# A change to a kernel

A Trainium2 kernel in raw Bass. Each change is traced through the code before it is run; then its result is given, and at the end why.

## The inputs

From the reference program:

~~~python
kernel_name = 'mk_metaformer_d2_conv_nchw256_r4_e6bd26'
~~~

The reference program's inputs, by name, type and shape:

~~~text
x: float32 [8, 64, 32, 32]
L0_conv_Wq: float32 [128, 64]
L0_conv_bq: float32 [128]
L0_conv_Wk: float32 [16, 64]
L0_conv_bk: float32 [16]
L0_conv_Wv: float32 [16, 64]
L0_conv_bv: float32 [16]
L0_conv_Wout: float32 [64, 128]
L0_conv_bout: float32 [64]
L0_ffn_Wr: float32 [64, 8]
L0_ffn_br: float32 [8]
L0_ffn_W1: float32 [8, 64, 128]
L0_ffn_b1: float32 [8, 128]
L0_ffn_W2: float32 [8, 128, 64]
L0_ffn_b2: float32 [8, 64]
L0_ffn_gamma: float32 [64]
L0_ffn_beta: float32 [64]
L1_conv_weight: float32 [64, 64, 3, 3]
L1_ffn_gate_w: float32 [64, 8]
L1_ffn_gate_b: float32 [8]
L1_ffn_W1: float32 [8, 64, 128]
L1_ffn_b1: float32 [8, 128]
L1_ffn_W2: float32 [8, 128, 64]
L1_ffn_b2: float32 [8, 64]
~~~

## The kernel

This version passes the check below. Parts that the changes do not touch are left out, as marked.

~~~python
from contextlib import ExitStack
import numpy as np
import concourse.bass as bass
from concourse import mybir
F32 = mybir.dt.float32
F32R = mybir.dt.float32r
I32 = mybir.dt.int32
ALU = mybir.AluOpType
ACT = mybir.ActivationFunctionType
X = mybir.AxisListType.X
B, C, H, W = 8, 64, 32, 32
S = H * W
P = 128
# ... lines 14 to 16 left out
E, F = 8, 128
UNITS = 4 * PAIRS
UT_ = 2
HALF = S // 2
TAPS = 9
CAPACITY = float(-(-B * S * 5 // (4 * E)))
LN_C_EPS, LN_T_EPS = 1e-6, 1e-5
K_ID, K_CEN, K_IC, K_HEAD, K_REV, K_PAIR, K_HL = 0, 128, 256, 512, 520, 528, 530
# ... lines 25 to 30 stand in the diff
    def done(self, instruction):
        instruction.then_inc(self.sem, 1)
        self.n += 1
    def wait(self):
        self.eng.wait_ge(self.sem, self.base + self.n)
def ge(eng, sem, value):
    if not isinstance(value, int) or value > 0:
        eng.wait_ge(sem, value)
RING = (("f", 0, 0), ("f", 1, 0), ("f", 2, 0), ("a", 0, 2), ("f", 3, 0), ("f", 4, 0), ("a", 1, 2), ("f", 5, 0), ("f", 6, 0),
        ("f", 7, 0))
def turns():
    n = {}
    for b in range(-2, B):
        for layer, k, ahead in RING:
            if 0 <= b + ahead < B:
                n[layer, k, b + ahead] = len(n)
# ... lines 47 to 53 stand in the diff
        "a_vT1+1 f_output6-1 b_conv0+1 b_conv1+1 a_hidden1+2 b_to_tokens+1 a_output+2 f_output7-1 a_z_turned+2 "
        "f_hidden5 f_hidden6 f_start f_output0 f_output1 f_output2 f_bias b_to_channels+1 f_hidden7 b_gates+1 f_hidden0+1 "
# ... lines 56 to 63 stand in the diff
        "a_square0+1 a_select+2 f_gelu5-1 b_channels f_gelu6-1 f_gelu7-1 b_exp a_square1+1 f_gelu0 f_gelu1 f_gelu2 "
        "a_hidden0+2 b_gates_out a_image0+1 a_image1+1 f_gelu3 b_scale+1 f_gelu4 a_hidden1+2 a_z_copy+2 b_square+1 "
        "f_result-1"
    ).split(),
)
ATTENTION_PLAN = dict(
    pool=(
        "rstd1_0 qnorm2-1 rstd1_1 rstd2_0-1 rstd2_1-1 qnorm3-1 qnorm0 qnorm1 rstd2_2-1 rstd2_3-1"
    ).split(),
    pe=(
        "attend3 kv_to_tokens+1 queries2+1 context+1 queries3+1 context_turned+1 q_to_channels0+1 centre0+2 "
        "context_out+1 u_to_channels1 q_to_channels1+1 centre1+2 residual0+1 attend0+1 residual1+1 attend1+1 "
        "set_fold+2 u_to_channels2 set_outputs+2 q_to_channels2+1 xn_to_channels0+2 xn_to_channels1+2 set_second-2 "
        "keys_values0+2 keys_values1+2 residual2+1 u_to_channels3 attend2+1 q_to_channels3+1 u_to_channels0+1 "
        "queries0+2 residual3+1 queries1+2"
    ).split(),
    vec=(
        "query_sum2-2 query_max3-2 sum_squares1_1-1 normalise1_0-1 sum_squares2_0-2 query_sum3-2 normalise1_1-1 "
        "sum_squares2_1-2 set_bo-1 normalise2_0-2 set_conv-2 normalise2_1-2 key_max-1 query_max0-1 set_layer1-2 "
        "query_max1-1 query_sum0-1 key_norm-1 query_sum1-1 pick_context-1 sum_squares2_2-2 set_fold+1 "
        "order_rows0+2 block_diagonal-1 sum_squares2_3-2 query_max2-1 sum_squares1_0 normalise2_2-2 order_rows1+2 "
        "normalise2_3-2"
    ).split(),
    act=(
        "query_exp1+1 tokens_kv+1 query_channels0+1 square1_0+2 query_exp2+1 outputs+1 query_channels1+1 "
        "square1_1+2 u_channels1 query_exp3+1 set_fold+2 residual0+1 u_channels2 residual1+1 query_channels2+1 "
        "channels1_0+2 channels1_1+2 set_outputs+2 set_second-2 keys_values0+2 u_channels3 keys_values1+2 "
        "residual2+1 query_channels3+1 key_exp+2 u_channels0+1 query_exp0+2 residual3+1"
    ).split(),
)
MOST_AHEAD = 2
def parts_of(plan):
    for token in plan:
        name = token.rstrip("0123456789").rstrip("+-") if "+" in token or "-" in token else token
        yield name, int(token[len(name):] or 0)
# ... lines 99 to 132 left out
def build(nc, x, consts, wqb, bq2, wkv, bkv, wout, bout2, wr, br, w1a, b1a, w2ta, b2ta, gammab, betab,
          wconv, wcs, gw, gbb, w1b, b1b, w2b, b2b, selb, out):
    ctx = ExitStack()
    with ctx:
        def sb(name, shape, dt=F32):
            return ctx.enter_context(nc.sbuf_tensor(name, shape, dt))
# ... lines 139 to 142 left out
        K = sb("K", [P, K_N])
        ident = K[:, K_ID:K_ID + P]
        cen = K[:, K_CEN:K_CEN + P]
        ic = K[:, K_IC:K_IC + 256]
# ... lines 147 to 180 left out
        GW = sb("GW", [P, 2, E])
        GBB = sb("GBB", [P, TILES, E])
        W1B = sb("W1B", [P, E, F])
        B1B = sb("B1B", [F, E])
        W2B = sb("W2B", [F, E, C])
        B2X = sb("B2X", [P, 4, P])
        GB = sb("GB", [P, E, S])
# ... lines 188 to 196 stand in the diff
        rstd1_ = sb("rstd1", [P, 2 * TILES])
        XNT = sb("XNT", [P, TILES, P])
        XN = sb("XN", [P, 2, S])
        KV = sb("KV", [C, S])
# ... lines 201 to 220 left out
        u8 = sb("u8", [P, E])
# ... lines 222 to 231 left out
        W1S = sb("W1S", [P, 2, F])
# ... lines 233 to 242 left out
        BOB = TA[0:C, 2:4, :].rearrange("p t c -> p (t c)")
# ... lines 244 to 263 left out
        SLOTS = [HB[:, k, :] for k in range(4)] + [XC[:, k, :] for k in range(2, 4)]
        HG = [[SLOTS[(E * b + e) % len(SLOTS)] for e in range(E)] for b in range(B)]
        ZC = QS[:, 1, :]
        OUT = W1stage[0:C, :, :].rearrange("p a n -> p (a n)")
        spread = nc.dram_tensor("spread", (B, E, S), F32).ap()
        ps = ctx.enter_context(nc.psum_tensor("ps", [P, 8, HALF], F32))
        s = {name: sem(name) for name in (
            "ld_const", "ld_x0", "ld_x1", "ld_x2", "ld_x3", "ld_att", "ld_ffn0", "ld_conv", "ld_ffn1", "memsets", "set_dve", "set_w2",
            "set_woc", "set_bo", "set_wocev", "set_w2ev", "set_b2ev", "set_fold", "set_folded",
# ... lines 273 to 275 left out
            "ss2", "var2", "rstd2", "u", "uT_ps", "uT",
            "router_dve", "router_pe", "router_act",
            "a_sel", "a_z_ps", "a_zc", "a_zT", "a_z", "a_sq", "a_ss", "a_var", "a_rstd", "a_zn", "a_zg", "a_t",
# ... lines 279 to 290 stand in the diff
        TURN = turns()
        def image(tile, b):
# ... lines 293 to 299 stand in the diff
            xp = x.rearrange("(q i) c n -> q (i c) n", i=2)
            sp.dma_start(K[:, :], consts).then_inc(s["ld_const"], 16)
            sp.dma_start(XR[:, 0, :], xp[0]).then_inc(s["ld_x0"], 16)
            for dst, src in ((WKV[:, :], wkv), (BKV[:, :], bkv), (WQB[:, :], wqb), (BQ2[:, :], bq2),
                             (WOUT[:, :], wout), (BOUT2[:, :], bout2), (BETA[:, :], betab)):
                sp.dma_start(dst, src).then_inc(s["ld_att"], 16)
            for p in range(1, PAIRS):
                for h in range(2):
                    sp.dma_start(XC[:, p, h * HALF:(h + 1) * HALF].rearrange("p (y x) -> p y x", x=W),
                                 xp[p].rearrange("p (y h x) -> p h y x", h=2, x=W)[:, h]).then_inc(s[f"ld_x{p}"], 16)
            for dst, src in ((WR[:, :], wr), (BR[:, :], br), (W1A[:, :, :], w1a), (B1A[:, :], b1a),
                             (W2TA[:, :, :], w2ta), (B2TA[:, :], b2ta), (GAMMA[:, :], gammab)):
                sp.dma_start(dst, src).then_inc(s["ld_ffn0"], 16)
            for dst, src in ((GWstage[:, :], gw), (GBB[:, :, :], gbb), (B1B[:, :], b1b),
                             (W1B[:, :, :], w1b), (W2B[:, :, :], w2b)):
                sp.dma_start(dst, src).then_inc(s["ld_ffn1"], 16)
            sp.wait_ge(s["memsets"], MEMSETS)
            for h in range(2):
                for j in range(4):
                    sp.dma_start(B2X[4 * h + j:E * TILES:TILES, j, h * C:(h + 1) * C], b2b[0:E, :]).then_inc(s["ld_ffn1"], 16)
            for dst, src, step, sig in ((WCstage, wconv, 0, "ld_conv"), (WCS, wcs, SET_SIGNS, "ld_conv")):
                ge(sp, s["set_dve"], step)
                sp.dma_start(dst, src).then_inc(s[sig], 16)
            def store(b):
                sp.wait_ge(s["f_out"], b + 1)
                sp.dma_start(out[b], OUT).then_inc(s["f_stored"], 16)
            for b in range(B):
                sp.wait_ge(s["b_cwt"], b + 1)
# ... lines 328 to 334 stand in the diff
            store(B - 1)
            sp.wait_ge(s["f_stored"], 16 * B)
# ... lines 337 to 343 stand in the diff
            def rstd(var, out_, n, k, var_sem, rstd_sem):
                pool.wait_ge(s[var_sem], k)
                pool.tensor_tensor(out_, var, pow_half[:, 0:n], ALU.pow).then_inc(s[rstd_sem], 1)
            def rstd1(h):
                def part(p, par):
                    cols = slice(h * TILES, (h + 1) * TILES)
                    rstd(var1[:, cols], rstd1_[:, cols], TILES, 2 * p + h + 1, "var1", "rstd1")
                return part
            def qnorm(g):
                def part(p, par):
                    n = 4 * p + g
                    pool.wait_ge(s["rqsum"], n + 1)
                    q = QS[:, n % 2, :].rearrange("p (g d) -> p g d", d=KD)
                    pool.tensor_tensor(q, q, rqsum[:, n % 2, :].unsqueeze(2).broadcast_to([P, 32, KD]), ALU.mult)\
                        .then_inc(s["qnorm"], 1)
                return part
            def rstd2_(g):
                def part(p, par):
                    n = 4 * p + g
                    rstd(var2[:, n % 2, :], rstd2[:, n % 2, :], 4, n + 1, "var2", "rstd2")
# ... lines 364 to 366 left out
                         + [(f"{name}{g}", part(g)) for g in range(4)
                            for name, part in (("qnorm", qnorm), ("rstd2_", rstd2_))])
            def a_rstd(k):
# ... lines 370 to 377 stand in the diff
            def centre(h):
                def part(p, par):
                    if p == 0:
                        pe.wait_ge(s["x"], h + 1)
                        pe.wait_ge(s["ld_const"], 16)
                    else:
                        pe.wait_ge(s[f"ld_x{p}"], 2 * 16)
                        pe.wait_ge(s[("bd", "m")[h]], p)
                    for t in range(4 * h, 4 * h + 4):
                        ins = mm(SA[:, t * P:(t + 1) * P], XC[:, p, t * P:(t + 1) * P], cen, start=True, stop=True)
                    ins.then_inc(s["centred"], 1)
                return part
            def xn_to_channels(h):
                def part(p, par):
                    pe.wait_ge(s["xn_tok"], 2 * p + h + 1)
                    for t in range(4 * h, 4 * h + 4):
                        ins = pe.transpose(SA[:, t * P:(t + 1) * P], XNT[:, t, :], ident)
                    ins.then_inc(s["xnT"], 1)
                return part
            def keys_values(h):
                def part(p, par):
                    pe.wait_ge(s["xn"], 2 * p + h + 1)
                    if p == 0:
                        pe.wait_ge(s["set_folded"], 2)
                    mm(ps[0:C, h, :], WKV[:, :], XN[:, p % 2, h * HALF:(h + 1) * HALF], start=True, stop=True)\
                        .then_inc(s["kv_ps"], 1)
                return part
            def kv_to_tokens(p, par):
# ... lines 406 to 409 left out
            def context(p, par):
# ... lines 411 to 414 left out
            def context_turned(p, par):
# ... lines 416 to 418 left out
            def context_out(p, par):
                pe.wait_ge(s["bd"], p + 1)
                if p == 0:
                    pe.wait_ge(s["set_wocev"], 1)
                    pe.wait_ge(s["set_dve"], SET_BO)
# ... lines 424 to 445 left out
                def part(p, par):
                    n = 4 * p + g
                    pe.wait_ge(s["qnorm"], n + 1)
                    if n >= 1:
                        pe.wait_ge(s["qT"], n)
                    for r in range(4):
                        ins = pe.transpose(ps[:, QT_BANK, r * P:(r + 1) * P], QS[:, n % 2, r * P:(r + 1) * P], ident)
                    ins.then_inc(s["qT_ps"], 1)
                return part
            def residual(g):
                def part(p, par):
                    n = 4 * p + g
                    a = ps[:, AT_BANK[n % 2], :]
                    if n == 0:
                        pe.wait_ge(s["set_folded"], 2)
                        pe.wait_ge(s["set_wocev"], 1)
                    if n >= 2:
# ... lines 463 to 469 stand in the diff
            def attend(g):
                def part(p, par):
                    n = 4 * p + g
                    a = ps[:, AT_BANK[n % 2], :]
                    pe.wait_ge(s["m"], p + 1)
                    pe.wait_ge(s["qT"], n + 1)
                    for r in range(4):
                        ins = mm(a[:, r * P:(r + 1) * P], QT[:, n % 2, r, :], M[:, p % 2, r % 2, :],
                                 start=False, stop=(r == 3), skip_group_check=True)
                    ins.then_inc(s["att"], 1)
                return part
            def u_to_channels(g):
# ... lines 482 to 495 stand in the diff
                pe.wait_ge(s["set_dve"], SET_FOLD)
                pe.wait_ge(s["ld_att"], LD_ATT)
                mm(ps[:, 5, 0:256], FOLD, WQB[:, :], start=True, stop=True)
                mm(ps[:, 5, 256:256 + C], FOLD, WKV[:, :], start=True, stop=True).then_inc(s["set_fold"], 1)
            def set_outputs(p, par):
                pe.wait_ge(s["ld_const"], 16)
                pe.wait_ge(s["ld_att"], LD_ATT)
                mm(ps[:, 6, 0:P], WOUT[:, :], ic[0:C, 0:P], start=True, stop=True).then_inc(s["set_woc"], 1)
                mm(ps[0:C, 7, 0:P], BOUT2[:, :], ic[0:C, 0:P], start=True, stop=True).then_inc(s["set_bo"], 1)
            def set_second(p, par):
# ... lines 506 to 510 left out
                mm(ps[0:E, Q_BANK[1], 0:C], B2TA[:, :], ic[0:C, C:P], start=True, stop=True).then_inc(s["set_w2"], 1)
# ... lines 512 to 536 left out
            def first_layer(layer, k, b, weights, tokens):
                n = TURN[layer, k, b]
                ge(pe, s["gelu"], n - 1)
                for c in range(2):
                    mm(ps[:, H_BANKS[n % 2][c], :], weights[half(c), :], tokens(half(c)),
                       start=True, stop=True).then_inc(s["h"], 1)
# ... lines 543 to 549 stand in the diff
                for k in range(2):
                    pe.wait_ge(s["a_sel"], 4 * b + 2 * k + 2)
                    pe.wait_ge(s["gelu"], TURN["a", k, b] + 1)
                    for c in range(2):
                        ins = mm(ps[c * C:(c + 1) * C, A_BANK, :], W2S[:, k, :], HA[:, k, c * HALF:(c + 1) * HALF],
                                 start=(k == 0), stop=(k == 1), skip_group_check=True)
                ins.then_inc(s["a_z_ps"], 1)
            def a_z_turned(b, par):
# ... lines 558 to 562 left out
                def part(b, par):
                    pe.wait_ge(s["a_vlo"], b + 1)
                    ge(pe, s["a_img"], 2 * b + h)
                    for j in range(4):
                        ins = pe.transpose(ps[:, A_BANK, j * P:(j + 1) * P].bitcast(F32R),
                                           VS[:, 2 * j + h].rearrange("p k c -> p (k c)"), ident_r[:, :])
                    ins.then_inc(s["a_vT"], 1)
# ... lines 570 to 584 left out
            def b_to_tokens(b, par):
# ... lines 586 to 589 left out
            def b_to_channels(b, par):
# ... lines 591 to 595 left out
            def b_gates(b, par):
# ... lines 597 to 601 left out
            def b_gates_turned(b, par):
                pe.wait_ge(s["b_top"], 16 * (b + 1))
                pe.transpose(ps[0:E * TILES, B_BANK, 0:P], CW[:, :], ident).then_inc(s["b_cwT"], 1)
# ... lines 605 to 607 left out
                def part(b, par):
                    if e == 0:
                        pe.wait_ge(s["b_et"], b + 1)
                    first_layer("f", e, b, W1B[:, e, :], lambda rows: ET[rows, par, :])
                return part
            def f_start(b, par):
                pe.wait_ge(s["b_t"], b + 1)
                ge(pe, s["f_out"], b - 1)
                for j in range(4):
                    ins = mm(acc(b)[:, j * P:(j + 1) * P], TF[:, par, j].rearrange("p h c -> p (h c)"), ident,
                             start=(j == 0), stop=False, is_transpose=True, skip_group_check=True)
                ins.then_inc(s["f_start"], 1)
            def f_bias(b, par):
                pe.wait_ge(s["b_cwt"], b + 1)
                for j in range(4):
                    ins = mm(acc(b)[:, j * P:(j + 1) * P], B2X[:, j, :], GT[:, par, :], start=False, stop=False,
                             skip_group_check=True)
# ... lines 625 to 631 stand in the diff
                    ins.then_inc(s["f_w2"], 1)
                return part
            pe.wait_ge(s["set_dve"], SET_F1)
            periods(PLAN["pe"], dict(
                [(f"f_hidden{e}", f_hidden(e)) for e in range(E)]
                    + [(f"a_hidden{k}", a_hidden(k)) for k in range(2)]
                    + [("a_output", a_output), ("a_z_turned", a_z_turned), ("a_vT0", a_vT(0)), ("a_vT1", a_vT(1)),
                       ("b_conv0", b_conv(0)), ("b_conv1", b_conv(1)), ("b_to_tokens", b_to_tokens), ("b_to_channels", b_to_channels),
# ... lines 640 to 643 left out
        def _(vec):
            vr = vec.tensor_reduce
            tt = vec.tensor_tensor
            st = steps_of(vec, s["set_dve"])
            def split(hi, lo, whole):
                st.done(vec.tensor_copy(hi, whole))
                st.wait()
                st.done(tt(lo, whole, f32(hi), ALU.subtract))
# ... lines 652 to 658 stand in the diff
                st.done(vec.tensor_scalar(other[:, :], row0[:, :], -1.0, 1.0, ALU.mult, ALU.add))
                st.done(tt(FOLD, ident, cen, ALU.subtract))
                st.wait()
                st.done(vec.scalar_tensor_tensor(FOLD, FOLD, row0_64[:, 0:1], ident, ALU.mult, ALU.add))
                assert st.n == SET_FOLD
            def set_bo(p, par):
                st.done(tt(row32[:, :], ident[:, 0:1], ident[:, 32:33], ALU.add))
                vec.wait_ge(s["set_bo"], 1)
                vec.wait_ge(s["ld_att"], LD_ATT)
                st.done(vec.tensor_copy(BOB[:, C:P], ps[0:C, 7, C:P]))
                st.wait()
                st.done(vec.scalar_tensor_tensor(BOB[:, 0:C], BETA[0:C, :], row32[0:C, 0:1], ps[0:C, 7, 0:C],
                                                 ALU.mult, ALU.add))
                st.wait()
                view = BOR.rearrange("p (k n) -> p k n", n=P)
                both = BOB.unsqueeze(1).broadcast_to([C, 2, P])
                st.done(vec.tensor_copy(view, both))
                st.wait()
                st.done(tt(view[32:C], both[32:C], f32(view[32:C]), ALU.subtract))
                assert st.n == SET_BO
            def set_conv(p, par):
# ... lines 680 to 686 stand in the diff
                vec.wait_ge(s["ld_conv"], 32)
                st.done(vr(CSCALE[:, :], WCS, X, ALU.add, apply_absolute_value=True))
                st.wait()
                st.done(vec.tensor_scalar(CSCALE[:, :], CSCALE[:, :], 1.0 / (C * TAPS), None, ALU.mult))
# ... lines 691 to 697 stand in the diff
            def variance(ss, var, eps, k, ss_sem, var_sem):
                vec.wait_ge(s[ss_sem], k)
                vec.tensor_scalar(var, ss, 1.0 / C, eps, ALU.mult, ALU.add).then_inc(s[var_sem], 1)
            def order_rows(h):
                def part(p, par):
                    if p > 0:
                        return
                    vec.wait_ge(s["ld_x0"], 16)
                    vec.tensor_copy(XC[:, p, h * HALF:(h + 1) * HALF].rearrange("p (y x) -> p y x", x=W),
                                    XR[:, p, :].rearrange("p (y h x) -> p h y x", h=2, x=W)[:, h])\
                        .then_inc(s["x"], 1)
                return part
            def sum_squares1(h):
                def part(p, par):
                    vec.wait_ge(s["sq1"], 2 * p + h + 1)
                    cols = slice(h * TILES, (h + 1) * TILES)
                    vr(ss1[:, cols], SQ1[:, 4 * h:4 * h + 4, :].rearrange("p t (b c) -> p (t b) c", b=2), X, ALU.add)\
                        .then_inc(s["ss1"], 1)
                    variance(ss1[:, cols], var1[:, cols], LN_C_EPS, 2 * p + h + 1, "ss1", "var1")
                return part
            def normalise1(h):
                def part(p, par):
                    vec.wait_ge(s["rstd1"], 2 * p + h + 1)
                    tt(XNT[:, 4 * h:4 * h + 4, :].rearrange("p t (b c) -> p (t b) c", b=2), tiles(ps[:, h, :]),
                       rstd1_[:, h * TILES:(h + 1) * TILES].unsqueeze(2).broadcast_to([P, TILES, C]), ALU.mult)\
                        .then_inc(s["xn_tok"], 1)
                return part
            def key_max(p, par):
                vec.wait_ge(s["kv"], 2 * p + 2)
                vr(nkmax[:, :], KV[0:32, :], X, ALU.max, negate=True).then_inc(s["kmax"], 1)
            def key_norm(p, par):
# ... lines 729 to 731 left out
                vec.tensor_scalar(r01[:, :], pairmask, rksum[:, 0:1], None, ALU.mult).then_inc(s["rk"], 1)
            def pick_context(p, par):
# ... lines 734 to 736 left out
                vec.tensor_scalar(Z[:, :, :], own[0], r01[:, 0:1], None, ALU.mult).then_inc(s["z"], 1)
# ... lines 738 to 740 left out
            def block_diagonal(p, par):
# ... lines 742 to 746 left out
            def query_max(g):
                def part(p, par):
# ... lines 749 to 752 left out
                    vr(qmax[:, :], q, X, ALU.max).then_inc(s["qmax"], 1)
# ... lines 754 to 760 left out
                def part(p, par):
                    n = 4 * p + g
                    vec.wait_ge(s["qexp"], n + 1)
                    ge(vec, s["rqsum"], n)
                    vr(qsum[:, :], QS[:, n % 2, :].rearrange("p (g d) -> p g d", d=KD), X, ALU.add)\
                        .then_inc(s["qsum"], 1)
                    vec.wait_ge(s["qsum"], n + 1)
                    vec.reciprocal(rqsum[:, n % 2, :], qsum[:, :]).then_inc(s["rqsum"], 1)
                return part
            def sum_squares2(g):
                def part(p, par):
                    n = 4 * p + g
                    vec.wait_ge(s["sq2"], n + 1)
                    vr(ss2[:, n % 2, :], SQ2[:, n % 2], X, ALU.add).then_inc(s["ss2"], 1)
                    variance(ss2[:, n % 2, :], var2[:, n % 2, :], LN_T_EPS, n + 1, "ss2", "var2")
                return part
            def normalise2(g):
                def part(p, par):
                    n, k = 4 * p + g, g % 2
                    a = ps[:, AT_BANK[k], :].rearrange("p (j b x c) -> p b j x c", j=UT_, b=2, x=2)
                    r = rstd2[:, k, :].rearrange("p (j b) -> p b j", b=2)
                    vec.wait_ge(s["rstd2"], n + 1)
                    vec.wait_ge(s["t_res"], n + 1)
                    tt(U[:, 2 * p:2 * p + 2, UT_ * g:UT_ * g + UT_, :], a[:, :, :, 1, :],
                       r.unsqueeze(3).broadcast_to([P, 2, UT_, C]), ALU.mult).then_inc(s["u"], 1)
                return part
            pair_periods("vec", [(f"{name}{h}", part(h)) for h in range(2) for name, part in (
                                     ("order_rows", order_rows), ("sum_squares1_", sum_squares1), ("normalise1_", normalise1))]
                         + [("key_max", key_max), ("key_norm", key_norm), ("pick_context", pick_context),
                            ("block_diagonal", block_diagonal), ("set_fold", set_fold), ("set_bo", set_bo),
                            ("set_conv", set_conv),
                            ("set_layer1", set_layer1)]
                         + [(f"{name}{g}", part(g)) for g in range(4) for name, part in (
                             ("query_max", query_max), ("query_sum", query_sum), ("sum_squares2_", sum_squares2),
# ... lines 795 to 801 stand in the diff
            def softmax(src, dst, m, a_step):
                rd.wait()
                rd.done(vr(RV[:, m], R[:, src, :], X, ALU.max, negate=True))
# ... lines 805 to 807 left out
                rd.done(vec.tensor_scalar(R[:, dst, :], R[:, dst, :], RV[:, m + 2], None, ALU.mult))
# ... lines 809 to 867 left out
            def a_sum(b, par):
                vec.wait_ge(s["a_zT"], b + 1)
                tt(by_pairs(ZA), paired(ps[:, A_BANK, :]), by_pairs(image(U, b)), ALU.add).then_inc(s["a_z"], 1)
            def a_sum_squares(k):
                def part(b, par):
                    vec.wait_ge(s["a_sq"], 2 * b + k + 1)
                    vr(ssA[:, :], SQA[:, :, :], X, ALU.add).then_inc(s["a_ss"], 1)
                    variance(ssA[:, :], varA[:, :], (LN_T_EPS, LN_C_EPS)[k], 2 * b + k + 1, "a_ss", "a_var")
                return part
            def a_zn(b, par):
                vec.wait_ge(s["a_rstd"], 2 * b + 1)
                tt(ZN[:, :, :], ZA[:, :, :], bcast(rstdA[:, :]), ALU.mult).then_inc(s["a_zn"], 1)
                vec.wait_ge(s["a_zn"], b + 1)
                tt(ZG, ZN, GAMMA[:, :].unsqueeze(1).broadcast_to([P, TILES, C]), ALU.mult).then_inc(s["a_zg"], 1)
            def a_residual(b, par):
                vec.wait_ge(s["a_zg"], b + 1)
                tt(TAS[par][:, :, :], image(T, b), ZG[:, :, :], ALU.add).then_inc(s["a_t"], 1)
            def a_centre(b, par):
                vec.wait_ge(s["a_t"], b + 1)
                vr(sumA[:, :], TAS[par][:, :, :], X, ALU.add).then_inc(s["a_sum"], 1)
                vec.wait_ge(s["a_sum"], b + 1)
                vec.scalar_tensor_tensor(XA[:, :, :], bcast(sumA[:, :]), -1.0 / C, TAS[par][:, :, :], ALU.mult, ALU.add)\
                    .then_inc(s["a_xc"], 1)
            def a_normalise(b, par):
                vec.wait_ge(s["a_rstd"], 2 * b + 2)
                tt(V[:, :, :], XA[:, :, :], bcast(rstdA[:, :]), ALU.mult).then_inc(s["a_v"], 1)
                vec.wait_ge(s["a_v"], b + 1)
                split_tokens(V, VS, b, "a_vhi", "a_vlo", "a_vT")
            def b_residual(b, par):
                vec.wait_ge(s["b_cvT"], b + 1)
                ge(vec, s["f_start"], b - 1)
                tt(TF[:, par], by_pairs(TAS[par][:, :, :]), paired(ps[:, B_BANK, :]), ALU.add).then_inc(s["b_t"], 1)
            def b_centre(b, par):
                vec.wait_ge(s["b_t"], b + 1)
                vr(sumB[:, :], TF[:, par].rearrange("p j h c -> p (j h) c"), X, ALU.add).then_inc(s["b_sum"], 1)
# ... lines 903 to 906 left out
            def b_sum_squares(b, par):
                vec.wait_ge(s["b_sq"], b + 1)
                vr(ssB[:, :], SQB[:, :, :], X, ALU.add).then_inc(s["b_ss"], 1)
                variance(ssB[:, :], varB[:, :], LN_T_EPS, b + 1, "b_ss", "b_var")
            def b_normalise(b, par):
                vec.wait_ge(s["b_rstd"], b + 1)
                ge(vec, s["b_eT"], b)
                tt(EN[:, :, :], XB[:, :, :], bcast(rstdB[:, :]), ALU.mult).then_inc(s["b_en"], 1)
            def b_logits(b, par):
# ... lines 916 to 923 left out
            def b_probs(b, par):
                vec.wait_ge(s["b_exp"], b + 1)
# ... lines 926 to 931 left out
            def b_first(b, par):
# ... lines 933 to 935 left out
            def b_second(b, par):
                steps = steps_of(vec, s["b_top"], 16 * b + 9)
                largest(vec, steps, P, TILES, G[:, 6], rev, gv[:, 3, :], G[:, 3], G[:, 4], gq[:, 1, :], G[:, 7])
            def b_weights(b, par):
# ... lines 940 to 943 left out
                ge(vec, s["b_cwT"], b)
                steps.done(tt(CW[:, :].rearrange("p (e h j) -> p j h e", h=2, j=4),
                              G[:, 8].rearrange("p (j h) e -> p j h e", h=2),
                              G[:, 2].rearrange("p (j h) e -> p j h e", h=2), ALU.mult))
            def f_gated(e):
                def part(b, par):
                    vec.wait_ge(s["gelu"], TURN["f", e, b] + 1)
                    vec.wait_ge(s[f"spread{e}"], 16 * (b + 1))
# ... lines 952 to 958 stand in the diff
                       ("b_weights", b_weights), ("a_sum", a_sum), ("a_ss0", a_sum_squares(0)), ("a_zn", a_zn),
                       ("a_residual", a_residual), ("a_centre", a_centre), ("a_ss1", a_sum_squares(1)), ("a_normalise", a_normalise)]))
        @block.scalar
        def _(act):
            av = act.activation
            def square1(h):
                def part(p, par):
                    act.wait_ge(s["centred"], 2 * p + h + 1)
                    av(SQ1[:, 4 * h:4 * h + 4, :].rearrange("p t c -> p (t c)"), ps[:, h, :], ACT.Square)\
                        .then_inc(s["sq1"], 1)
                return part
            def channels1(h):
                def part(p, par):
                    act.wait_ge(s["xnT"], 2 * p + h + 1)
                    if p >= 2:
                        act.wait_ge(s["q_ps"], 4 * (p - 2) + 2 * h + 2)
                    if p == 0:
                        act.wait_ge(s["set_dve"], SET_FOLD)
                    av(XN[:, p % 2, h * HALF:(h + 1) * HALF], ps[:, h, :], ACT.Identity, bias=row0[:, 0:1],
                       scale=other[:, 0:1]).then_inc(s["xn"], 1)
                return part
            def keys_values(h):
                def part(p, par):
                    act.wait_ge(s["kv_ps"], 2 * p + h + 1)
                    if p >= 1:
                        act.wait_ge(s["kvT_ps"], p)
                    av(KV[:, h * HALF:(h + 1) * HALF], ps[0:C, h, :], ACT.Identity, bias=BKV[:, 0:1])\
                        .then_inc(s["kv"], 1)
                return part
            def key_exp(p, par):
# ... lines 989 to 991 left out
            def tokens_kv(p, par):
                act.wait_ge(s["kvT_ps"], p + 1)
                av(KVT[:, :, :].rearrange("p t c -> p (t c)"), SA[:, 0:TILES * C], ACT.Copy).then_inc(s["kvT"], 1)
            def outputs(p, par):
# ... lines 996 to 998 left out
                av(M[:, p % 2].rearrange("p i n -> p (i n)"), ps[:, 1, 0:2 * P], ACT.Copy).then_inc(s["m"], 1)
            def query_exp(g):
                def part(p, par):
                    n = 4 * p + g
                    act.wait_ge(s["qsub"], n + 1)
                    av(QS[:, n % 2, :], QS[:, n % 2, :], ACT.Exp).then_inc(s["qexp"], 1)
                return part
            def query_channels(g):
                def part(p, par):
                    n = 4 * p + g
                    act.wait_ge(s["qT_ps"], n + 1)
                    if n >= 2:
                        act.wait_ge(s["att"], n - 1)
                    av(QT[:, n % 2].rearrange("p r n -> p (r n)"), ps[:, QT_BANK, :], ACT.Copy).then_inc(s["qT"], 1)
                return part
            def residual(g):
                def part(p, par):
# ... lines 1016 to 1020 left out
                    av(SQ2[:, k], ps[:, AT_BANK[k], :].rearrange("p (r x c) -> p r x c", x=2, c=C)[:, :, 1, :],
                       ACT.Square).then_inc(s["sq2"], 1)
                    for i in range(2):
                        ins = av(T[:, 2 * p + i, UT_ * g:UT_ * g + UT_, :], a[:, :, i, 0, :], ACT.Copy)
                    ins.then_inc(s["t_res"], 1)
                return part
            def u_channels(g):
# ... lines 1028 to 1035 stand in the diff
                av(WQB[:, :], ps[:, 5, 0:256], ACT.Copy)
                av(WKV[:, :], ps[:, 5, 256:256 + C], ACT.Copy).then_inc(s["set_folded"], 1)
                act.wait_ge(s["set_folded"], 1)
                av(WQB[0:1, 0:P], BQ2[0:1, :], ACT.Copy)
                av(WQB[C:C + 1, P:2 * P], BQ2[0:1, :], ACT.Copy).then_inc(s["set_folded"], 1)
            def set_outputs(p, par):
                act.wait_ge(s["set_woc"], 1)
                av(WOC[:, :], ps[:, 6, 0:P], ACT.Copy).then_inc(s["set_wocev"], 1)
            def set_second(p, par):
                act.wait_ge(s["set_w2"], 2)
                av(W2A[:, :, :].rearrange("p e c -> p (e c)"), ps[:, Q_BANK[0], :], ACT.Copy).then_inc(s["set_w2ev"], 1)
# ... lines 1047 to 1056 left out
            av(R[:, 1, :], R[:, 0, :], ACT.Exp, bias=RV[:, 0], accum_out=RV[:, 1]).then_inc(s["router_act"], 1)
            act.wait_ge(s["router_dve"], RD_MAX2)
            av(R[:, 7, :], R[:, 6, :], ACT.Exp, bias=RV[:, 3], accum_out=RV[:, 4]).then_inc(s["router_act"], 1)
            act.wait_ge(s["router_dve"], RD_DIFF)
            av(RV[:, 8], RV[:, 10], ACT.Exp, scale=-1.0).then_inc(s["router_act"], 1)
            av(gelu_table[:, :], R[:, 1, 0:1], ACT.Gelu)
            def a_select(b, par):
                ge(act, s["a_z_ps"], b)
                for k in range(2):
                    e = act.value_load(IDX[0:1, bass.ds(2 * b + k, 1)], min_val=0, max_val=E - 1)
                    av(W1S[:, k], W1A[:, bass.ds(e, 1), :].rearrange("p a f -> p (a f)"), ACT.Copy)
                    av(B1S[:, k:k + 1], B1A[:, bass.ds(e, 1)], ACT.Copy).then_inc(s["a_sel"], 1)
                    av(W2S[:, k, :], W2A[:, bass.ds(e, 1), :].rearrange("p a c -> p (a c)"), ACT.Copy,
                       scale=WI[:, bass.ds(b, 1), k:k + 1].rearrange("p a k -> p (a k)")).then_inc(s["a_sel"], 1)
            def a_gelu(k):
                def part(b, par):
                    n = TURN["a", k, b]
                    act.wait_ge(s["h"], 2 * (n + 1))
                    act.wait_ge(s["a_sel"], 4 * b + 2 * k + 2)
                    av(HA[:, k, :], HID[n % 2], ACT.Gelu, bias=B1S[:, k:k + 1]).then_inc(s["gelu"], 1)
                return part
            def a_z_copy(b, par):
# ... lines 1079 to 1081 left out
                av(ZC, ps[:, A_BANK, :], ACT.Identity, bias=bias).then_inc(s["a_zc"], 1)
            def a_square(k):
                def part(b, par):
                    act.wait_ge(s[("a_z", "a_xc")[k]], b + 1)
                    av(SQA[:, :, :], (ZA, XA)[k][:, :, :], ACT.Square).then_inc(s["a_sq"], 1)
                return part
            def a_image(h):
                def part(b, par):
                    act.wait_ge(s["a_vT"], 2 * b + h + 1)
                    if h == 0:
                        ge(act, s["b_conv"], b - 1)
                    av(VP[:, par, h + 1:h + H:2, 1:W + 1],
                       ps[:, A_BANK, :].rearrange("p (y x) -> p y x", x=W), ACT.Copy).then_inc(s["a_img"], 1)
                return part
            def b_scale(b, par):
                act.wait_ge(s["b_conv"], b + 1)
                av(CV[:, :], ps[:, B_BANK, :], ACT.Copy, scale=CSCALE[:, 0:1]).then_inc(s["b_cv"], 1)
            def b_square(b, par):
                act.wait_ge(s["b_xc"], b + 1)
                av(SQB[:, :, :], XB[:, :, :], ACT.Square).then_inc(s["b_sq"], 1)
            def b_channels(b, par):
                act.wait_ge(s["b_eT"], b + 1)
                av(ET[:, par, :], ps[:, B_BANK, :], ACT.Copy).then_inc(s["b_et"], 1)
            def b_exp(b, par):
                act.wait_ge(s["b_lg"], 3 * b + 3)
                av(G[:, 1], G[:, 1], ACT.Exp).then_inc(s["b_exp"], 1)
            def b_gates_out(b, par):
                act.wait_ge(s["b_cwT"], b + 1)
                ge(act, s["f_bias"], b - 1)
                av(GT[0:E * TILES, par, :], ps[0:E * TILES, B_BANK, 0:P], ACT.Copy).then_inc(s["b_cwt"], 1)
            def f_gelu(e):
                def part(b, par):
                    n = TURN["f", e, b]
                    act.wait_ge(s["h"], 2 * (n + 1))
                    ge(act, s["f_w2"], 8 * b + e + 1 - len(SLOTS))
                    av(HG[b][e], HID[n % 2], ACT.Gelu, bias=B1B[:, e:e + 1]).then_inc(s["gelu"], 1)
                return part
            def f_result(b, par):
                act.wait_ge(s["f_w2"], 8 * b + 8)
# ... lines 1121 to 1124 left out
                ins.then_inc(s["f_out"], 1)
# ... lines 1126 to 1144 left out
def constants():
# ... lines 1146 to 1149 left out
    for i in range(2):
        rows = slice(i * C, (i + 1) * C)
# ... lines 1152 to 1163 left out
def kernel(**inputs):
# ... lines 1165 to 1172 left out
    for i in range(2):
        rows = slice(i * C, (i + 1) * C)
# ... lines 1175 to 1205 left out
~~~

## The check

Each version is built for the chip and then run in the instruction-level simulator with its race detector on. The run must end, and the outputs must be finite and agree with the reference within bounds. A version can fail by a data race, a semaphore race, a deadlock, NaN or inf, wrong values, a read of memory that it has not written, or a refusal by the build. The simulator fills memory that was never written with NaN and refuses most reads of bytes that still belong to an earlier tile. The race detector takes semaphore waits and drains, with what follows from them, as order. Queue order serves between TensorE's matmuls and transposes, except in the row-tile case below; on another engine it does not order a compute instruction's write after an earlier compute instruction's read, whatever the distance. It also counts as data races, when nothing orders them, two engines on one PSUM bank and 32-partition quadrant, reads included; two matmuls from different row tiles of one tiling mode into one bank and quadrant; and two Pool instructions in which different Q7 cores both read or both write the same 16 partitions, the cores being counted from each operand's start partition. A wait on an engine's compute instruction covers its earlier compute instructions. Most reads of SBUF or PSUM bytes last written under another tensor's name are refused, padding included.

## Change 1, to the kernel above

~~~diff
--- before.py
+++ after.py
@@ -25,6 +25,11 @@
 K_N = 532
 def steps_of(eng, sem, base=0):
     return Steps(eng, sem, base)
+POOL_EXPERTS = (4, 7)
+def gated(b, e):
+    on_pool = e in POOL_EXPERTS
+    mine = [x for x in range(E) if (x in POOL_EXPERTS) == on_pool]
+    return "f_pg" if on_pool else "f_hg", len(mine) * b + mine.index(e) + 1
 class Steps:
     def __init__(self, eng, sem, base):
         self.eng, self.sem, self.base, self.n = eng, sem, base, 0
@@ -47,7 +52,7 @@
     return n
 PLAN = dict(
     pool=(
-        "b_rstd+1 a_rstd0+2 a_rstd1+2"
+        "b_rstd+1 a_rstd0+2 a_rstd1+2 f_gated4 f_gated7-1"
     ).split(),
     pe=(
         "f_output3-1 f_output4-1 f_hidden2 a_hidden0+2 b_gates_turned f_hidden3 f_hidden4 a_vT0+1 f_output5-1 "
@@ -56,8 +61,8 @@
         "f_hidden1+1"
     ).split(),
     vec=(
-        "b_probs b_first a_ss1+1 b_second b_weights a_normalise+1 f_gated5-1 f_gated6-1 f_gated7-1 f_gated0 "
-        "b_residual+1 b_centre+1 f_gated1 b_ss+1 a_sum+2 f_gated2 a_ss0+2 b_normalise+1 f_gated3 a_zn+2 f_gated4 "
+        "b_probs b_first a_ss1+1 b_second b_weights a_normalise+1 f_gated5-1 f_gated6-1 f_gated0 "
+        "b_residual+1 b_centre+1 f_gated1 b_ss+1 a_sum+2 f_gated2 a_ss0+2 b_normalise+1 f_gated3 a_zn+2 "
         "b_logits+1 a_residual+2 a_centre+2"
     ).split(),
     act=(
@@ -188,9 +193,9 @@
         XC = sb("XC", [P, PAIRS, S])
         T = sb("T", [P, B, TILES, C])
         U = sb("U", [P, B, TILES, C])
-        UT = sb("UT", [P, B, 4, P + 1])
+        UT = sb("UT", [P, B, 4, P])
+        USUM = sb("USUM", [P, B, 4])
         XR = T[:, :, :, :].rearrange("p (q i) t c -> p q (i t c)", i=2)
-        IDS = sb("IDS", [P, P + 1])
         SQ1 = sb("SQ1", [P, TILES, P])
         ss1 = sb("ss1", [P, 2 * TILES])
         var1 = sb("var1", [P, 2 * TILES])
@@ -279,12 +284,12 @@
             "a_sum", "a_xc", "a_v", "a_vhi", "a_vlo", "a_vT", "a_img",
             "b_conv", "b_cv", "b_cvT", "b_t", "b_sum", "b_xc", "b_sq", "b_ss", "b_var", "b_rstd", "b_en",
             "b_eT", "b_et", "b_gate", "b_lg", "b_exp", "b_top", "b_cwT", "b_cwt", "b_out",
-            "h", "gelu", "f_hg", "f_start", "f_bias", "f_w2", "f_out", "f_stored",
+            "h", "gelu", "f_hg", "f_pg", "f_start", "f_bias", "f_w2", "f_out", "f_stored",
         ) + tuple(f"spread{e}" for e in range(E))}
         block = ctx.enter_context(nc.Block())
         SA = ps[:, 0:2, :].rearrange("p a n -> p (a n)")
         Q_BANK, QT_BANK, AT_BANK, UT_BANK = (2, 3), 4, (5, 6), 7
-        MEMSETS = 9
+        MEMSETS = 8
         A_BANK, B_BANK, ACC_BANK = 0, 1, (2, 7)
         H_BANKS = ((3, 4), (5, 6))
         HID = [ps[:, k[0]:k[1] + 1, :].rearrange("p a n -> p (a n)") for k in H_BANKS]
@@ -293,7 +298,7 @@
             return tile[:, bass.ds(b, 1), :, :].rearrange("p a t c -> p (a t) c")
         def f32(ap):
             return ap.bitcast(F32)
-        SET_FOLD, SET_BO, SET_SIGNS, SET_CONV, SET_F1 = 7, 12, 14, 16, 18
+        SET_FOLD, SET_BO, SET_SIGNS, SET_CONV, SET_F1 = 6, 11, 13, 15, 17
         LD_ATT, LD_FFN0, LD_FFN1 = 7 * 16, 7 * 16, 13 * 16
         @block.sync
         def _(sp):
@@ -328,7 +333,9 @@
                 sp.dma_start(spread[b].rearrange("e (t n) -> (e t) n", n=P), GT[0:E * TILES, b % 2, :]).then_inc(s["b_out"], 16)
                 sp.wait_ge(s["b_out"], 16 * (b + 1))
                 for e in range(E):
-                    ge(sp, s["f_hg"], 8 * (b - 1) + e + 1)
+                    if b > 0:
+                        signal, count = gated(b - 1, e)
+                        sp.wait_ge(s[signal], count)
                     sp.dma_start(GB[:, e, :], spread[b, e:e + 1, :].broadcast_to([P, S])).then_inc(s[f"spread{e}"], 16)
                 if b > 0:
                     store(b - 1)
@@ -337,7 +344,7 @@
         @block.gpsimd
         def _(pool):
             for tile, value in ((pow_half[:, :], -0.5), (ones[:, :], 1.0), (f32(ones_r[:, :]), 1.0 / HEADS),
-                                (IDS[:, P:P + 1], 1.0), (GW[:, :, :], 0.0),
+                                (GW[:, :, :], 0.0),
                                 (f32(VP[:, :, :, :]), 0.0), (f32(WC[:, :, :, :]), 0.0), (GT[:, :, :], 0.0),
                                 (B2X[:, :, :], 0.0)):
                 pool.memset(tile, value).then_inc(s["memsets"], 1)
@@ -370,8 +377,15 @@
                 return lambda b, par: rstd(varA[:, :], rstdA[:, :], TILES, 2 * b + k + 1, "a_var", "a_rstd")
             def b_rstd(b, par):
                 rstd(varB[:, :], rstdB[:, :], TILES, b + 1, "b_var", "b_rstd")
+            def f_gated(e):
+                def part(b, par):
+                    pool.wait_ge(s["gelu"], TURN["f", e, b] + 1)
+                    pool.wait_ge(s[f"spread{e}"], 16 * (b + 1))
+                    pool.tensor_tensor(HG[b][e], HG[b][e], GB[:, e, :], ALU.mult).then_inc(s["f_pg"], 1)
+                return part
             periods(PLAN["pool"], dict(
-                [("a_rstd0", a_rstd(0)), ("a_rstd1", a_rstd(1)), ("b_rstd", b_rstd)]))
+                [("a_rstd0", a_rstd(0)), ("a_rstd1", a_rstd(1)), ("b_rstd", b_rstd)]
+                + [(f"f_gated{e}", f_gated(e)) for e in POOL_EXPERTS]))
         @block.tensor
         def _(pe):
             mm = pe.matmul
@@ -463,7 +477,10 @@
                         pe.wait_ge(s["u"], n - 1)
                     for j in range(UT_):
                         t = g + 4 * j
-                        ins = mm(a[:, j * 256:(j + 1) * 256], XC[:, p, t * P:(t + 1) * P], ic, start=(j == 0), stop=False,
+                        both = a[:, j * 256:(j + 1) * 256].rearrange("p (i x c) -> p i x c", i=2, x=2)
+                        mm(both[:, :, 0, :], XC[:, p, t * P:(t + 1) * P], ident, start=(j == 0), stop=False,
+                           is_transpose=True, skip_group_check=True)
+                        ins = mm(both[:, :, 1, :], XC[:, p, t * P:(t + 1) * P], cen, start=False, stop=False,
                                  skip_group_check=True)
                     ins.then_inc(s["at_open"], 1)
                 return part
@@ -482,14 +499,11 @@
                 def part(p, par):
                     n = 4 * p + g
                     pe.wait_ge(s["u"], n + 1)
-                    if n == 0:
-                        pe.wait_ge(s["memsets"], MEMSETS)
                     if n >= 1:
                         pe.wait_ge(s["uT"], n)
                     for i in range(2):
-                        ins = mm(ps[:, UT_BANK, i * (P + 1):(i + 1) * (P + 1)],
-                                 U[:, 2 * p + i, UT_ * g:UT_ * g + UT_, :].rearrange("p h c -> p (h c)"), IDS[:, :],
-                                 start=True, stop=True)
+                        ins = pe.transpose(ps[:, UT_BANK, i * P:(i + 1) * P],
+                                           U[:, 2 * p + i, UT_ * g:UT_ * g + UT_, :].rearrange("p h c -> p (h c)"), ident)
                     ins.then_inc(s["uT_ps"], 1)
                 return part
             def set_fold(p, par):
@@ -543,7 +557,7 @@
             def a_hidden(k):
                 def part(b, par):
                     pe.wait_ge(s["a_sel"], 4 * b + 2 * k + 1)
-                    first_layer("a", k, b, W1S[:, k, :], lambda rows: UT[rows, b, :, 0:P])
+                    first_layer("a", k, b, W1S[:, k, :], lambda rows: UT[rows, b, :, :])
                 return part
             def a_output(b, par):
                 ge(pe, s["a_img"], 2 * b)
@@ -625,7 +639,8 @@
                 ins.then_inc(s["f_bias"], 1)
             def f_output(e):
                 def part(b, par):
-                    pe.wait_ge(s["f_hg"], 8 * b + e + 1)
+                    signal, count = gated(b, e)
+                    pe.wait_ge(s[signal], count)
                     for c in range(2):
                         ins = mm(acc(b)[c * C:(c + 1) * C, :], W2B[:, e, :], HG[b][e][:, c * HALF:(c + 1) * HALF],
                                  start=False, stop=(e == E - 1), skip_group_check=True)
@@ -652,7 +667,6 @@
             def set_fold(p, par):
                 vec.wait_ge(s["ld_const"], 16)
                 st.done(vec.tensor_copy(ident_r[:, :], ident))
-                st.done(vec.tensor_copy(IDS[:, 0:P], ident))
                 st.done(tt(row0[:, :], ident[:, 0:1], ident[:, C:C + 1], ALU.add))
                 st.wait()
                 st.done(vec.tensor_scalar(row0_64[:, :], row0[:, :], -float(C), None, ALU.mult))
@@ -680,7 +694,7 @@
                 vec.wait_ge(s["ld_conv"], 16)
                 st.done(vec.tensor_scalar(WCstage, WCstage, 0.0, 2.0, ALU.is_gt, ALU.mult))
                 st.wait()
-                vec.wait_ge(s["memsets"], 7)
+                vec.wait_ge(s["memsets"], 6)
                 st.done(vec.tensor_scalar(WC[:, :, 1:4, :], WCstage.rearrange("p (x y) c -> p x y c", x=3), -1.0, None,
                                           ALU.add))
                 assert st.n == SET_SIGNS
@@ -691,7 +705,7 @@
                 assert st.n == SET_CONV
             def set_layer1(p, par):
                 vec.wait_ge(s["ld_ffn1"], LD_FFN1)
-                vec.wait_ge(s["memsets"], 5)
+                vec.wait_ge(s["memsets"], 4)
                 for h in range(2):
                     st.done(vec.tensor_copy(GW[h * C:(h + 1) * C, h, :], GWstage[h * C:(h + 1) * C, :]))
                 assert st.n == SET_F1, st.n
@@ -795,7 +809,7 @@
                              ("normalise2_", normalise2))])
             rd = steps_of(vec, s["router_dve"])
             vec.wait_ge(s["uT"], UNITS)
-            rd.done(vr(u8[:, :], UT[:, :, :, P], X, ALU.add))
+            rd.done(vr(u8[:, :], USUM[:, :, :], X, ALU.add))
             assert rd.n == RD_U8
             vec.wait_ge(s["router_pe"], 1)
             rd.done(vec.scalar_tensor_tensor(R[:, 0, :], ps[0:E, QT_BANK, 0:E], 1.0 / S, BR[:, :], ALU.mult, ALU.add))
@@ -952,7 +966,7 @@
                     tt(HG[b][e], HG[b][e], GB[:, e, :], ALU.mult).then_inc(s["f_hg"], 1)
                 return part
             periods(PLAN["vec"], dict(
-                [(f"f_gated{e}", f_gated(e)) for e in range(E)]
+                [(f"f_gated{e}", f_gated(e)) for e in range(E) if e not in POOL_EXPERTS]
                     + [("b_residual", b_residual), ("b_centre", b_centre),
                        ("b_ss", b_sum_squares), ("b_normalise", b_normalise), ("b_logits", b_logits),
                        ("b_probs", b_probs), ("b_first", b_first), ("b_second", b_second),
@@ -1028,8 +1042,10 @@
                 def part(p, par):
                     n = 4 * p + g
                     act.wait_ge(s["uT_ps"], n + 1)
-                    src = ps[:, UT_BANK, 0:2 * (P + 1)].rearrange("p (b n) -> p b n", b=2)
-                    av(UT[:, 2 * p:2 * p + 2, g, :], src, ACT.Copy).then_inc(s["uT"], 1)
+                    for i in range(2):
+                        ins = av(UT[:, 2 * p + i, g, :], ps[:, UT_BANK, i * P:(i + 1) * P], ACT.Identity,
+                                 accum_out=USUM[:, 2 * p + i, g:g + 1])
+                    ins.then_inc(s["uT"], 1)
                 return part
             def set_fold(p, par):
                 act.wait_ge(s["set_fold"], 1)
~~~

### Trace

**1. Hunks in order.**
- Helpers: `POOL_EXPERTS = (4, 7)`, and `gated(b, e)`, which returns a semaphore name and a count.
- Plans: Pool gains `f_gated4 f_gated7-1`; VectorE loses `f_gated7-1` and `f_gated4`.
- Buffers: `UT` narrows to P columns, `USUM` is new, `IDS` goes.
- Semaphores: `f_pg` is new, `MEMSETS` goes 9 to 8, and the `SET_*` constants drop by one.
- SP: the refill of `GB` waits on `gated(b - 1, e)`.
- Pool: the `IDS` memset goes; `f_gated(e)` multiplies `HG` by `GB`.
- PE: `residual` splits its `ic` matmul into a transpose and a `cen` matmul; `u_to_channels` transposes instead of multiplying by `IDS`; `a_hidden` reads the narrower `UT`; `f_output` waits on `gated`.
- VectorE: the `IDS` copy goes, two memset waits drop by one, `u8` sums `USUM`.
- ACT: `u_channels` makes two copies with `accum_out`.

**2. Setup counts.** The memset order is now pow_half, ones, ones_r, GW (4th), VP, WC (6th), GT, B2X (8th). The waits of 4 before writing `GW`, 6 before writing `WC`, and `MEMSETS = 8` match. `set_fold` does ident_r, row0, row0_64, other, FOLD, FOLD, which is 6 = `SET_FOLD`. `set_bo` adds 5 to give 11; the remaining constants each fall by the same one. These close.

**3. `u_to_channels` and `USUM`.** Each transpose writes 128 fp32 columns of bank 7, at 0 and at 128. Nothing accumulates between them, so a second bit clear does no harm to data. `ident` lies in `K`, and `centre` for p = 0 waits `ld_const` earlier on PE. The dropped `MEMSETS` wait protected only the column of ones in `IDS`. ACT writes `USUM[:, 2p+i, g:g+1]` for 4 pairs, 2 images and 4 groups: all 8 × 4 columns. VectorE waits `uT >= UNITS` before reducing `[P, 8, 4]` to `u8[P, 8]`. The increment is on the second ACT copy, and a wait on it covers the first. The sum over 128 positions equals what the ones column gave. Closed.

**4. `residual`.** The view `(i x c)` gives 2 × 64 columns for x = 0 and the same for x = 1. Does the transpose disturb the accumulation? The Trainium skill's PSUM page says that an fp32 transpose sets the written bits, unlike narrow-output ones. Only j = 0's transpose has `start=True`; it clears the bank first. The later writes go to disjoint columns whose bits are clear, so they overwrite. `attend` then adds where the bits are set. `f_start` uses the same flags on an fp32 transpose. The columns match the use of `ic[0:C, 0:C]` as identity and `ic[0:C, C:P]` as centring. No fault.

**5. VectorE's own gated counts.** `mine` is [0, 1, 2, 3, 5, 6]. In a period the plan runs 5 and 6 of b-1, then 0 to 3 of b. The completion sequence is 0,1,2,3 of image 0, then 5,6 of image 0, then 0 of image 1. That agrees with `6b + index + 1`.

**6. Pool's gated counts.** `mine` is [4, 7]: expert 4 expects `2b + 1`, expert 7 expects `2b + 2`. `parts_of` gives ("f_gated4", 0) and ("f_gated7", -1). The body of `periods` is left out; the plan tokens and `MOST_AHEAD` show a period k running image k + offset. Period 0 runs 4 of image 0; period 1 runs 4 of image 1, then 7 of image 0. The second increment of `f_pg` therefore comes from expert 4 of image 1, while `f_output7(0)` waits `f_pg >= 2` as if it came from 7 of image 0. That would let PE read `HG[0][7]` with nothing ordering it after Pool's multiply. Whether execution gets that far is the next question.

**7. Can Pool reach `f_gated4(1)`?** Pool's queue in period 1 is `b_rstd(2)`, `a_rstd0(3)`, `a_rstd1(3)`, `f_gated4(1)`, `f_gated7(0)`. `a_rstd0(3)` waits `a_var >= 2*3 + 0 + 1 = 7`.

The producer is VectorE's `a_ss0(3)` (token `a_ss0+2`, period 1), which waits `a_sq >= 7`. `a_sq` is incremented by ACT's `a_square0+1` and `a_square1+1`. ACT's periods -1, 0 and 1 cover images 0, 1 and 2: six increments. The seventh is `a_square0(3)`, first in ACT's period 2.

**8. What precedes ACT's period 2?** The last token of ACT's plan is `f_result-1`, so period 1 ends with `f_result(0)`. It has `act.wait_ge(s["f_w2"], 8 * b + 8)`, here 8. `f_w2` rises once per `f_output`. The eighth is `f_output7(0)`, PE period 1 (`f_output7-1`), which waits `f_pg >= 2`. Pool has issued only `f_gated4(0)` by then, so `f_pg` is at most 1. The second increment lies behind `a_rstd0(3)` in Pool's queue.

The cycle is: Pool `a_rstd0(3)` → VectorE `a_ss0(3)` → ACT `a_square0(3)` → ACT `f_result(0)` → PE `f_output7(0)` → Pool `f_gated4(1)` → Pool `a_rstd0(3)`. `a_rstd1(3)` blocks in the same way. Before the change Pool held only reciprocal roots here, so its queue could wait for the following period without holding PE.

**9. Does an earlier wait already stop it?** `f_gated4(0)` in period 0 sits behind `a_rstd1(2)`, needing `a_var >= 6`. That needs `a_square1(2)` in ACT's period 1. Ahead of it are `f_gelu5(0)` to `f_gelu7(0)`, of which the last needs `f_w2 >= 2`: outputs 0 and 1, which PE issues in period 0. `b_exp(1)` rests on work placed in period 0. VectorE reaches `a_ss1(2)` after `b_probs(1)` and `b_first(1)`. So `f_gated4(0)` can run and `f_output4(0)` opens PE's period 1. The first closed cycle is the one in step 8.

**10. SP, slots and legality.** At b = 1, SP waits `f_pg >= 1` before refilling `GB` slot 4, and that is met. It then waits `f_pg >= 2` before slot 7 and joins the stall, adding no way out. `HG` slot reuse still follows `f_w2`. The Pool multiply is a float32 `ALU.mult` like the one in `qnorm`, with all operands in SBUF from partition 0, so it is legal.

**11. Weighing.** The count mismatch of step 6 is a genuine ordering fault, but the wait it weakens cannot be satisfied at image 0: the cycle stops Pool before the misleading increment. The cycle follows from queue order and unmet counts on every schedule. The forecast is a deadlock in period 1, with ACT in `f_result(0)`, PE in `f_output7(0)` and Pool in `a_rstd0(3)`.

Verdict before the run: it deadlocks (chance of passing: 3 in 100).

### Result

The version deadlocked.

~~~text
DeadlockException: Deadlock detected!
simulate(): machine quiescent with 46 timeline(s) still parked — deadlock:
  core 0 I-120: parked on SemWait { wait: SyncWait { sync_type: semaphore, id: 205, ant_name: Some("f_pg"), wait_mode: sem_ge_imm, wait_value: Some(2), wait_reg: None }, receive_overhead_ns: 0 }
  core 0 I-1343: parked on SemWait { wait: SyncWait { sync_type: semaphore, id: 205, ant_name: Some("f_pg"), wait_mode: sem_ge_imm, wait_value: Some(2), wait_reg: None }, receive_overhead_ns: 29 }
  core 0 I-2779: parked on SemWait { wait: SyncWait { sync_type: semaphore, id: 166, ant_name: Some("a_zT"), wait_mode: sem_ge_imm, wait_value: Some(4), wait_reg: None }, receive_overhead_ns: 7 }
[cut]
~~~

## Trying a fix

Step 8 found this: the parked waits for `f_pg` at 2 are `f_output7(0)` and the refill of `GB` slot 7, and `a_zT` at 4 is image 3. Pool needs `f_gated7-1` ahead of `a_rstd0+2`, and ahead of `f_gated4`, which also mends step 6's counts.

~~~diff
--- before.py
+++ after.py
@@ -53,5 +53,5 @@
 PLAN = dict(
     pool=(
-        "b_rstd+1 a_rstd0+2 a_rstd1+2 f_gated4 f_gated7-1"
+        "f_gated7-1 f_gated4 b_rstd+1 a_rstd0+2 a_rstd1+2"
     ).split(),
     pe=(
~~~

Pool now multiplies 7 of image b-1, then 4 of image b, so `f_pg` reads 2b+1 after expert 4 and 2b+2 after expert 7. ACT runs `f_gelu4` before `b_square+1`, and before the squares that `a_rstd0+2` needs, so neither multiply should close a new cycle. The new risk is a hold-up of `b_rstd+1` through `spread4`, or a race or wrong value in the later loop that the stall hid. The printed queues speak against both. Chance of passing: 87 in 100.

The patched version passed the check.

The pass confirms the new Pool order, which cures the fault: `f_gated7(0)` no longer waits behind `a_rstd0(3)`, and `f_pg` counts in the order that `gated` assumes. Both multiplies stay on Pool. The order puts `b_rstd+1` behind both of them. By the printed waits, `f_gated4` could also have stayed last, with only `f_gated7-1` moved to the front; that order was not run, and the patched version was not run on a chip.

## Why change 1 failed

An engine's queue runs in program order, so a wait at its head also holds every later instruction, ready or not.

Before the change `f_gated7-1` stood on VectorE ahead of `a_sum+2`, and all eight multiplies counted on `f_hg` in the order of the experts.

A chip would hang too (not run): the Trainium skill's page on debugging hangs lists unsatisfiable semaphore waits as a cause, and the cycle is in the code's own waits.

The trace in hindsight. Steps 6 to 8 decided it: Pool's order, `f_pg` at most 1, and the blocked `a_rstd0(3)`. The chain through `a_square0(3)` and `f_result(0)` is a real dependency, but the message shows a shorter one: `a_sum(3)` waits for `a_zT`, likely from `a_z_turned(3)`, which stands behind `f_output7(0)` on PE. VectorE therefore never reaches `a_ss0(3)`.

Step 9 is false in "`f_output4(0)` opens PE's period 1": `f_output3-1` opens it, and `f_output4-1` is second.

Step 6's second fault, the increment of `f_gated4(1)` counted as that of `f_gated7(0)`, is real by the counts but was never reached; the patched version lacks it. Step 6 read the left-out `periods` from its tokens, and the end of step 4 took the layout of `ic` on trust; the pass agrees with both in the simulator.

To carry over. When work that another engine waits for moves onto a software-pipelined queue, follow each wait ahead of it in that queue through the other queues, into later periods where it leads there, and check that the increments come in the order that the shared counter assumes.
